# A change to a kernel

A Trainium2 kernel in raw Bass. Each change is traced through the code before it is run; then its result is given, and at the end why.

## The inputs

From the reference program:

~~~python
kernel_name = 'mk_xattn_ffn_d1_seqx_r4_665f51'
~~~

The reference program's inputs, by name, type and shape:

~~~text
x: float32 [16, 256, 256]
ctx_1024: float32 [16, 256, 256]
L0_xattn_Wq: float32 [256, 256]
L0_xattn_bq: float32 [256]
L0_xattn_Wk: float32 [256, 256]
L0_xattn_bk: float32 [256]
L0_xattn_Wv: float32 [256, 256]
L0_xattn_bv: float32 [256]
L0_ffn_Wg: float32 [256, 8]
L0_ffn_W1: float32 [8, 256, 1024]
L0_ffn_b1: float32 [8, 1024]
L0_ffn_W2: float32 [8, 1024, 256]
L0_ffn_b2: float32 [8, 256]
~~~

## The kernel

This version passes the check below. Parts that the changes do not touch are left out, as marked.

~~~python
import math
from contextlib import ExitStack
import numpy as np
import concourse.bass as bass
from concourse import mybir
F32 = mybir.dt.float32
F16 = mybir.dt.float16
BF16 = mybir.dt.bfloat16
I32 = mybir.dt.int32
ALU = mybir.AluOpType
ACT = mybir.ActivationFunctionType
AX = mybir.AxisListType
P = 128
def build(nc, x_d, ctx_d, wq_d, bq_d, wk_d, bk_d, wv_d, bv_d, wg_d, w1_d, b1_d, w2_d, b2_d, out_d):
    B, S, D = x_d.shape
    E, _, FF = w1_d.shape
    N = B * S
    K = max(N * 2 // E, 1)
    NT = N // P
    TP = 4
    NP = NT // TP
    PAIR = TP * P
    DC = D // P
    FC = FF // P
    KT = K // P
    SC = S // P
    EPS = 1e-5
    XS = 4.0
    AS = 16.0
    QS = XS * AS
    PS = 4096.0
    FS = 256.0
    SCORE = 1.0 / (QS * QS * math.sqrt(D))
    BITS = 30
    ROUNDS = BITS // 2
    UNROLL = 5
    HOTS = 4
    KEEP = 5
    SPLIT = 1
    NOWHERE = float(N)
    with ExitStack() as stack:
        def sb(name, shape, dt=F32):
            return stack.enter_context(nc.sbuf_tensor(name, shape, dt))
        def sem(name):
            return stack.enter_context(nc.semaphore(name))
        rows_d = nc.dram_tensor("rows_d", [N, D + E], F32).ap()
        ident = sb("ident", [P, P])
# ... lines 48 to 58 left out
        eps = sb("eps", [P, TP]); minus = sb("minus", [P, TP])
# ... lines 60 to 71 left out
        ctx = sb("ctx", [P, TP, D])
        xn = sb("xn", [P, TP, D])
        xn2 = sb("xn2", [P, TP, D])
        st1 = sb("st1", [P, TP, 6]); mv1 = sb("mv1", [P, TP, 2])
        rstd1 = sb("rstd1", [P, TP]); nmr1 = sb("nmr1", [P, TP])
        st2 = sb("st2", [P, TP, 6]); mv2 = sb("mv2", [P, TP, 2])
        rstd2 = sb("rstd2", [P, TP]); nmr2 = sb("nmr2", [P, TP])
        xT = [sb(f"xT{i}", [P, DC, PAIR], F16) for i in "hl"]
        cT = [sb(f"cT{i}", [P, DC, PAIR], F16) for i in "hl"]
        qT = [sb(f"qT{i}", [P, DC, PAIR], F16) for i in "hl"]
        kT = [sb(f"kT{i}", [P, DC, PAIR], F16) for i in "hl"]
        v = [sb(f"v{i}", [P, TP, D], F16) for i in "hl"]
        prob = sb("prob", [P, TP, S])
        pT = [sb(f"pT{i}", [P, SC, PAIR], F16) for i in "hl"]
# ... lines 86 to 88 left out
        logit = sb("logit", [P, NT, E])
        gate = sb("gate", [P, NT, E])
        HT = NT // 2
# ... lines 92 to 110 left out
        ids_s = sb("ids_s", [P, KT], I32)
        ex = sb("ex", [P, KT, D + E])
        ge = sb("ge", [P, KT])
        exT = [sb(f"exT{i}", [P, DC, K], F16) for i in "hl"]
        w1r = sb("w1r", [P, DC, FF]); w2r = sb("w2r", [P, FC, D])
        w1 = [sb(f"w1{i}", [P, DC, FF], F16) for i in "hl"]
        w2 = [sb(f"w2{i}", [P, FC, D], F16) for i in "hl"]
# ... lines 118 to 124 left out
        bank = [stack.enter_context(nc.psum_tensor(f"bank{i}", [P, 2, 512], F32)) for i in range(4)]
        A_, B_, C_, D_ = bank
        names = """ld_x0 ld_x1 ld_x2 ld_w ld_wg ld_b ld_bv ld_b2 ld_ctx const0 const1 const2 const3 and_s same_s
            w_hi_s w_lo_s b_tr b_col b_qk
            ln1_st ln1_mv ln1_eps ln1_rstd ln1_mr ln1_nmr xn_rdy xbv
            x_tr x_hi x_lo c_tr c_hi c_lo q_mm q_hi q_lo k_mm k_hi k_lo v_mm v_hi v_lo
            s_mm s_max s_nb s_exp s_ri s_ris p_tr p_hi p_lo o_mm o_ev
            ln2_st ln2_mv ln2_eps ln2_rstd ln2_mr ln2_nmr xn2_rdy st_x1 st_xn
            x2_tr x2_ev l_mm l_ev
            gate_r st_gate key_tr key_ev init_s srch_tr srch_cmp srch_mm srch_sel srch_base srch_step
            kq_s kq_mm above_s tot_s pref_mm pos_a pos_s split_i early_s
            lo_s hot_s hie_s hi_s val_s id_mm id_ev ids_s_ idss_s gat_a gat_b ge_s ex_tr ex_hi ex_lo
            ld_w1 ld_w2 w1_hi_s w1_lo_s w2_hi_s w2_lo_s b1e_s b2e_s
            h_mm h_hi h_lo y_mm y_t y_o sc_done tick_g tick_s""".split()
        s = {n: sem(n) for n in names}
        block = stack.enter_context(nc.Block())
        MID0, MID1 = 3, NP - 3
        def phase_a(engine, body):
            for n in range(MID0):
                body(n, n)
            with engine.Fori(MID0, MID1 + 1) as n:
                body(n, None)
            for n in range(MID1 + 1, NP + 2):
                body(n, n)
        def runs(n, k, shift):
            return k is None or 0 <= k - shift < NP
        def half(a, h):
            return a[:, :, h * 2 * P:(h + 1) * 2 * P]
        def by_half(b, h):
            return b[:, h, :].rearrange("p (c k) -> p c k", c=2)
        def tiles(n):
            return bass.ds(n * TP, TP)
        @block.sync
        def _(sp):
# ... lines 159 to 173 left out
            def body(n, k):
                if runs(n, k, -1):
                    sp.wait_ge(s["c_tr"], n + 1)
                    sp.dma_start(ctx[:, :, :], cv[:, tiles(n + 1), :]).then_inc(s["ld_ctx"], 16)
                if k == 0:
                    sp.dma_start(xres[:, 2 * TP:NT, :], xv[:, 2 * TP:NT, :]).then_inc(s["ld_x2"], 16)
                if k == 1:
                    for e in range(E):
                        sp.dma_start(b2_bc[:, e, :], b2_d[e, :].partition_broadcast(P)).then_inc(s["ld_b2"], 16)
                    sp.dma_start(w1r[:, :, :], w1_d[0].rearrange("(c p) f -> p c f", p=P)).then_inc(s["ld_w1"], 16)
                    sp.dma_start(w2r[:, :, :], w2_d[0].rearrange("(c p) f -> p c f", p=P)).then_inc(s["ld_w2"], 16)
                if runs(n, k, 2):
                    sp.wait_ge(s["xn2_rdy"], TP * (n - 1))
                    sp.dma_start(rv[:, tiles(n - 2), 0:D], xn2[:, :, :]).then_inc(s["st_xn"], 16)
                if runs(n, k, 1):
                    sp.wait_ge(s["o_ev"], TP * n)
                    sp.dma_start(ov[:, tiles(n - 1), :], xres[:, tiles(n - 1), :]).then_inc(s["st_x1"], 16)
            phase_a(sp, body)
            sp.wait_ge(s["gate_r"], 1)
            sp.dma_start(rv[:, :, D:D + E], gate[:, :, :]).then_inc(s["st_gate"], 16)
            with sp.Fori(1, E) as e:
                sp.wait_ge(s["w1_lo_s"], 4 * e)
                sp.dma_start(w1r[:, :, :], w1_d[bass.ds(e, 1)].rearrange("o (c p) f -> p (o c) f", p=P)).then_inc(s["ld_w1"], 16)
                sp.wait_ge(s["w2_lo_s"], 4 * e)
                sp.dma_start(w2r[:, :, :], w2_d[bass.ds(e, 1)].rearrange("o (c p) f -> p (o c) f", p=P)).then_inc(s["ld_w2"], 16)
            sp.wait_ge(s["sc_done"], 16 * KT * E)
            sp.wait_ge(s["st_x1"], 16 * NP)
            sp.wait_ge(s["st_xn"], 16 * NP)
            sp.wait_ge(s["st_gate"], 16)
        @block.gpsimd
        def _(pool):
            pool.memset(ident[:], 0.0).then_inc(s["const0"], 1)
            pool.memset(before16[:], 1.0).then_inc(s["const0"], 1)
            pool.memset(pick[:], 0.0).then_inc(s["const0"], 1)
# ... lines 208 to 214 left out
            pool.memset(mhalf[:], -0.5).then_inc(s["const1"], 1)
            pool.memset(eps[:], EPS).then_inc(s["const1"], 1)
            pool.memset(minus[:], -1.0).then_inc(s["const1"], 1)
            pool.memset(onesf[:], 1.0).then_inc(s["const1"], 1)
            def ln_scale(mv, rstd, nmr, a, c, tl):
                pool.tensor_tensor(rstd[:, tl], mv[:, tl, 1], eps[:, tl], ALU.add).then_inc(s[a + "_eps"], 1)
                pool.wait_ge(s[a + "_eps"], c + 1)
                pool.tensor_tensor(rstd[:, tl], rstd[:, tl], mhalf[:, tl], ALU.pow).then_inc(s[a + "_rstd"], 1)
                pool.wait_ge(s[a + "_rstd"], c + 1)
                pool.tensor_tensor(nmr[:, tl], mv[:, tl, 0], rstd[:, tl], ALU.mult).then_inc(s[a + "_mr"], 1)
                pool.wait_ge(s[a + "_mr"], c + 1)
                pool.tensor_tensor(nmr[:, tl], nmr[:, tl], minus[:, tl], ALU.mult).then_inc(s[a + "_nmr"], 1)
            def ln1(n, first=False):
                for h in range(2):
                    pool.wait_ge(s["ln1_mv"], TP * n + 2 * h + 2)
                    if not first and h == 0:
                        pool.wait_ge(s["xn_rdy"], TP * n)
                    ln_scale(mv1, rstd1, nmr1, "ln1", 2 * n + h, slice(2 * h, 2 * h + 2))
            def add_bv(n):
                pool.wait_ge(s["xn_rdy"], TP * (n + 1))
                pool.tensor_tensor(xres[:, tiles(n), :], xres[:, tiles(n), :], bv_bc[:], ALU.add).then_inc(s["xbv"], 1)
            pool.wait_ge(s["const1"], 6)
            ln1(0, True)
            pool.wait_ge(s["ld_bv"], 16 * TP)
            add_bv(0)
            def body(n, k):
                if runs(n, k, -1):
                    ln1(n + 1)
                    add_bv(n + 1)
                if runs(n, k, 1):
                    for h in range(2):
                        pool.wait_ge(s["ln2_mv"], TP * (n - 1) + 2 * h + 2)
                        if k != 1 and h == 0:
                            pool.wait_ge(s["xn2_rdy"], TP * (n - 1))
                        ln_scale(mv2, rstd2, nmr2, "ln2", 2 * (n - 1) + h, slice(2 * h, 2 * h + 2))
                if k == 1:
                    pool.iota(apart[:], [[1, P]], base=P, channel_multiplier=-1).then_inc(s["const2"], 1)
                    pool.iota(iota8[:], [[0, NT], [1, KT]], base=0, channel_multiplier=0,
                              allow_small_or_imprecise_dtypes=True).then_inc(s["const2"], 1)
                    pool.iota(tileno[:], [[1, NT], [0, KT]], base=0, channel_multiplier=0,
                              allow_small_or_imprecise_dtypes=True).then_inc(s["const2"], 1)
                    pool.iota(partno[:], [[0, 1]], base=0, channel_multiplier=1,
                              allow_small_or_imprecise_dtypes=True).then_inc(s["const2"], 1)
            phase_a(pool, body)
            pool.iota(iota16[:], [[1, P], [0, NT]], base=0, channel_multiplier=0,
                      allow_small_or_imprecise_dtypes=True).then_inc(s["const3"], 1)
            rows_out = out_d.rearrange("b s d -> (b s) d")
            def gather(e, first):
                pool.wait_ge(s["ids_s_"], e + 1)
                if not first:
                    pool.wait_ge(s["ex_tr"], 4 * e)
                    pool.wait_ge(s["ge_s"], e)
                    pool.wait_ge(s["tick_g"], e)
                pool.tensor_tensor(pool_tick[:, 0:1], eps[:, 0:1], eps[:, 0:1], ALU.add).then_inc(s["tick_g"], 1)
                for t in range(KT):
                    pool.indirect_dma_start(out=ex[:, t, :], out_offset=None, in_=rows_d,
                                            in_offset=bass.IndirectOffsetOnAxis(ap=ids[:, t:t + 1], axis=0)
                                            ).then_inc(s["gat_a"] if t < KT // 2 else s["gat_b"], 16)
            def scatter(e, first):
                if not first:
                    pool.wait_ge(s["sc_done"], 16 * KT * e)
                for t in range(KT):
                    pool.wait_ge(s["y_o"], KT * e + t + 1)
                    if not first:
                        pool.wait_ge(s["tick_s"], KT * (e - 1) + t + 1)
                    pool.tensor_tensor(pool_tick[:, t + 1:t + 2], eps[:, 0:1], eps[:, 0:1], ALU.add).then_inc(s["tick_s"], 1)
                    pool.indirect_dma_start(out=rows_out, out_offset=bass.IndirectOffsetOnAxis(ap=ids_s[:, t:t + 1], axis=0),
                                            in_=yo[:, t, :], in_offset=None, compute_op=ALU.add).then_inc(s["sc_done"], 16)
# ... lines 283 to 293 left out
        def _(act):
            def hi(dst, src, mm, done, count, scale=1.0, bias=0.0, func=ACT.Identity):
                act.wait_ge(s[mm], count)
                act.activation(dst, src, func, bias=bias, scale=scale).then_inc(s[done], 1)
            def apply_ln(dst, rstd, nmr, a, n, done):
                for t in range(TP):
                    if t % 2 == 0:
                        act.wait_ge(s[a + "_nmr"], 2 * n + t // 2 + 1)
                    act.activation(dst[:, t, :], xres[:, bass.ds(n * TP + t, 1), :].rearrange("p o d -> p (o d)"), ACT.Identity,
                                   bias=nmr[:, t:t + 1], scale=rstd[:, t:t + 1]).then_inc(s[done], 1)
            def w1_hi(e, c):
                act.activation(w1[0][:, c], w1r[:, c], ACT.Copy, scale=FS).then_inc(s["w1_hi_s"], 1)
            apply_ln(xn, rstd1, nmr1, "ln1", 0, "xn_rdy")
            act.wait_ge(s["ld_w"], 48)
            act.activation(w_hi[:], w_raw[:], ACT.Copy, scale=AS).then_inc(s["w_hi_s"], 1)
            hi(xT[0][:], D_[:], "x_tr", "x_hi", 1, scale=XS)
            act.wait_ge(s["b_tr"], 1)
            act.activation(bcol[:], A_[:, 1, 0:NB1 + 2 * DC], ACT.Copy).then_inc(s["b_col"], 1)
            hi(cT[0][:], C_[:], "c_tr", "c_hi", 1, scale=XS)
            act.wait_ge(s["b_qk"], 1)
            def x1_ln(n, k):
                if k != 2:
                    act.wait_ge(s["x2_tr"], 2 * (n - 2))
                    act.wait_ge(s["st_xn"], 16 * (n - 2))
                apply_ln(xn2, rstd2, nmr2, "ln2", n - 2, "xn2_rdy")
            def body(n, k):
                if runs(n, k, 0):
                    for c in range(DC):
                        act.wait_ge(s["q_mm"], DC * n + c + 1)
                        if k != 0 and c == 0:
                            act.wait_ge(s["s_mm"], 2 * n)
                        act.activation(qT[0][:, c, :], A_[:, c, :], ACT.Identity, bias=bqk[:, c:c + 1]).then_inc(s["q_hi"], 1)
                    for c in range(DC):
                        act.wait_ge(s["k_mm"], DC * n + c + 1)
                        act.activation(kT[0][:, c, :], D_[:, c, :], ACT.Identity, bias=bqk[:, DC + c:DC + c + 1]).then_inc(s["k_hi"], 1)
                if runs(n, k, 1):
                    if k != 1:
                        act.wait_ge(s["o_mm"], TP * (n - 1))
                    for h in range(2):
                        hi(half(pT[0], h), by_half(B_, h), "p_tr", "p_hi", 2 * (n - 1) + h + 1)
                if runs(n, k, 2):
                    x1_ln(n, k)
                if runs(n, k, -1):
                    act.wait_ge(s["x_tr"], n + 1)
                    apply_ln(xn, rstd1, nmr1, "ln1", n + 1, "xn_rdy")
                if runs(n, k, 0):
                    act.wait_ge(s["v_mm"], n + 1)
                    if k != 0:
                        act.wait_ge(s["o_mm"], TP * n)
                    act.activation(v[0][:], A_[:].rearrange("p a (b d) -> p (a b) d", d=D), ACT.Identity).then_inc(s["v_hi"], 1)
                if runs(n, k, 2):
                    for h in range(2):
                        act.wait_ge(s["x2_tr"], 2 * (n - 2) + h + 1)
                        if k != 2 and h == 0:
                            act.wait_ge(s["l_mm"], 2 * (n - 2))
                        act.activation(half(xn2T, h), by_half(C_, h), ACT.Copy).then_inc(s["x2_ev"], 1)
                if runs(n, k, -1):
                    hi(xT[0][:], D_[:], "x_tr", "x_hi", n + 2, scale=XS)
                    hi(cT[0][:], C_[:], "c_tr", "c_hi", n + 2, scale=XS)
                if k == NP:
                    act.wait_ge(s["ld_w1"], 16)
                    for c in range(DC):
                        w1_hi(0, c)
                if runs(n, k, 0):
                    if k != 0:
                        act.wait_ge(s["p_tr"], 2 * n)
                        act.wait_ge(s["s_ri"], n)
                    for t in range(TP):
                        if t % 2 == 0:
                            act.wait_ge(s["s_nb"], 2 * n + t // 2 + 1)
                        act.activation(prob[:, t, :], B_[:, t // 2, (t % 2) * S:(t % 2 + 1) * S], ACT.Exp,
                                       bias=nbias[:, t:t + 1], scale=SCORE,
                                       accum_out=rsum[:, t:t + 1]).then_inc(s["s_exp"], 1)
            phase_a(act, body)
            act.wait_ge(s["l_ev"], NP)
            act.activation(gate[:], logit[:], ACT.Sigmoid).then_inc(s["gate_r"], 1)
            act.wait_ge(s["key_tr"], 1)
            act.activation(keyT[:], A_[:, 0, 0:2 * P].rearrange("p (a b) -> p a b", a=2), ACT.Sigmoid).then_inc(s["key_ev"], 1)
            def ex_hi(e, i):
                act.wait_ge(s["ex_tr"], 4 * e + i + 1)
                act.activation(exT[0][:, i % 2, (i // 2) * 512:(i // 2 + 1) * 512], D_[:, i % 2, :],
                               ACT.Copy, scale=XS).then_inc(s["ex_hi"], 1)
            def layer1(e, first):
                act.wait_ge(s["b1e_s"], e + 1)
                if first:
                    act.activation(act_tick[:], eps[:, 0:1], ACT.Gelu)
                for u in range(2 * FC):
                    h, f = u // FC, u % FC
                    if first and u == SPLIT:
                        ex_hi(0, 2)
                        ex_hi(0, 3)
                    act.wait_ge(s["h_mm"], 2 * FC * e + u + 1)
                    src = bank[(u % 4) // 2][:, u % 2, :]
                    if not (first and u < 2):
                        act.wait_ge(s["h_lo"], 2 * FC * e + u - 1)
                    act.activation(g32[:, u % 2, :], src, ACT.Gelu, bias=b1e[:, f:f + 1],
                                   scale=1.0 / (XS * FS))
                    if not first and f == 0:
                        act.wait_ge(s["y_mm"], KT * (e - 1) + (KT // 2) * (h + 1))
                    act.activation(hid[0][:, f, h * 512:(h + 1) * 512], src, ACT.Gelu, bias=b1e[:, f:f + 1],
                                   scale=1.0 / (XS * FS)).then_inc(s["h_hi"], 1)
            def layer2(e, first, last):
                act.wait_ge(s["ge_s"], e + 1)
                if not first:
                    act.wait_ge(s["sc_done"], 16 * KT * e)
                if not last:
                    act.wait_ge(s["ld_w1"], 16 * (e + 2))
                for t in range(KT):
                    if not last and t < DC:
                        w1_hi(e + 1, t)
                    act.wait_ge(s["y_t"], KT * e + t + 1)
                    act.activation(yo[:, t, :], yt[:, t % 2, :], ACT.Copy, scale=ge[:, t:t + 1]).then_inc(s["y_o"], 1)
                    if not last and t < 4:
                        ex_hi(e + 1, t)
            for i in range(2):
                ex_hi(0, i)
            act.wait_ge(s["st_x1"], 16 * NP)
            layer1(0, True)
            layer2(0, True, False)
# ... lines 413 to 418 left out
        def _(dve):
            def stats(n, st, mv, a, h):
                dve.memset(dve_tick[:, 2 * h:2 * h + 1], 0.0)
                for t in (2 * h, 2 * h + 1):
                    dve.bn_stats(st[:, t, :], xres[:, bass.ds(n * TP + t, 1), :].rearrange("p o d -> p (o d)")).then_inc(s[a + "_st"], 1)
                dve.wait_ge(s[a + "_st"], TP * n + 2 * h + 2)
                dve.memset(dve_tick[:, 2 * h + 1:2 * h + 2], 0.0)
                for t in (2 * h, 2 * h + 1):
                    dve.bn_aggr(mv[:, t, :], st[:, t, :]).then_inc(s[a + "_mv"], 1)
            def lo(dst, src, hi_, ready, count, done, scale=None):
                dve.wait_ge(s[ready], count)
                if scale is None:
                    dve.tensor_tensor(dst, src, hi_, ALU.subtract).then_inc(s[done], 1)
                else:
                    dve.scalar_tensor_tensor(dst, src, scale, hi_, ALU.mult, ALU.subtract).then_inc(s[done], 1)
            def w1_lo(e, j):
                c, cols = j // 2, slice((j % 2) * (FF // 2), (j % 2 + 1) * (FF // 2))
                dve.wait_ge(s["w1_hi_s"], DC * e + c + 1)
                dve.scalar_tensor_tensor(w1[1][:, c, cols], w1r[:, c, cols], FS, w1[0][:, c, cols],
                                         ALU.mult, ALU.subtract).then_inc(s["w1_lo_s"], 1)
# ... lines 439 to 459 left out
            def x1_stats(n, k, h):
                if k != 1 and h == 0:
                    dve.wait_ge(s["ln2_nmr"], 2 * (n - 1))
                dve.wait_ge(s["o_ev"], TP * (n - 1) + 2 * h + 2)
                stats(n - 1, st2, mv2, "ln2", h)
            def body(n, k):
# ... lines 466 to 491 left out
                if runs(n, k, 1):
                    dve.wait_ge(s["xbv"], n)
                    dve.wait_ge(s["s_ris"], n)
                    for t in range(TP):
# ... lines 496 to 498 left out
                        dve.scalar_tensor_tensor(xt, B_[:, t // 2, (t % 2) * D:(t % 2 + 1) * D], rinvs[:, t:t + 1], xt,
                                                 ALU.mult, ALU.add).then_inc(s["o_ev"], 1)
                        if k == NP and t % 2 == 1:
                            x1_stats(n, k, t // 2)
# ... lines 503 to 505 left out
                    lo(xT[1][:], D_[:], xT[0][:], "x_hi", n + 2, "x_lo", XS)
                if runs(n, k, 2) and k not in (NP - 1, NP):
                    dve.wait_ge(s["l_mm"], 2 * (n - 1))
                    dve.tensor_copy(logit[:, tiles(n - 2), :].rearrange("p (h t) e -> p h (t e)", h=2),
                                    C_[:, :, 0:2 * E]).then_inc(s["l_ev"], 1)
                if runs(n, k, 1) and k != NP:
                    for h in range(2):
                        x1_stats(n, k, h)
                if runs(n, k, 2) and k == NP:
                    dve.wait_ge(s["l_mm"], 2 * (n - 1))
                    dve.tensor_copy(logit[:, tiles(n - 2), :].rearrange("p (h t) e -> p h (t e)", h=2),
                                    C_[:, :, 0:2 * E]).then_inc(s["l_ev"], 1)
                if k == NP:
                    for j in range(4):
                        w1_lo(0, j)
                    search_constants()
                if runs(n, k, 0):
                    for h in range(2):
                        tl = slice(2 * h, 2 * h + 2)
                        dve.wait_ge(s["s_mm"], 2 * n + h + 1)
                        dve.tensor_reduce(nmax[:, tl], B_[:, h, :].rearrange("p (b k) -> p b k", k=S), AX.X, ALU.max, negate=True).then_inc(s["s_max"], 1)
                        if k != 0 and h == 0:
                            dve.wait_ge(s["s_exp"], TP * n)
                        dve.wait_ge(s["s_max"], 2 * n + h + 1)
                        dve.tensor_scalar(nbias[:, tl], nmax[:, tl], SCORE, math.log(PS), ALU.mult, ALU.add).then_inc(s["s_nb"], 1)
                if runs(n, k, 2) and k == NP - 1:
                    dve.wait_ge(s["l_mm"], 2 * (n - 1))
                    dve.tensor_copy(logit[:, tiles(n - 2), :].rearrange("p (h t) e -> p h (t e)", h=2),
                                    C_[:, :, 0:2 * E]).then_inc(s["l_ev"], 1)
            phase_a(dve, body)
            dve.wait_ge(s["init_s"], 6)
            dve.wait_ge(s["key_ev"], 1)
# ... lines 538 to 577 left out
            def places(e, first):
                if not first:
                    dve.wait_ge(s["id_mm"], e)
                dve.tensor_copy(lo_e[:], loi[:, :, bass.ds(e, 1)].rearrange("p t o -> p (t o)")).then_inc(s["lo_s"], 1)
                dve.tensor_copy(hi_e[:], hii[:, :, bass.ds(e, 1)].rearrange("p t o -> p (t o)")).then_inc(s["hie_s"], 1)
                dve.wait_ge(s["hie_s"], e + 1)
                dve.tensor_tensor(inhi[:], iota8[:], hi_e[:, :].unsqueeze(2).broadcast_to([P, NT, KT]), ALU.is_equal).then_inc(s["hi_s"], 1)
                dve.wait_ge(s["hi_s"], e + 1)
                dve.tensor_tensor(val[:, :, 0, :], inhi[:], tileno[:], ALU.mult).then_inc(s["val_s"], 1)
                dve.tensor_scalar(val[:, :, 1, :], inhi[:], partno[:, 0:1], None, ALU.mult).then_inc(s["val_s"], 1)
                dve.wait_ge(s["lo_s"], e + 1)
            def onehot(k0, k1):
                dve.tensor_tensor(oneh[:, k0:k1, :], iota16[:, k0:k1, :], lo_e[:, :].unsqueeze(1).broadcast_to([P, k1 - k0, NT]),
                                  ALU.is_equal).then_inc(s["hot_s"], 1)
            def read_list(e, first, from_=D_):
                dve.wait_ge(s["id_mm"], e + 1)
                if not first:
                    dve.wait_ge(s["ids_s_"], e)
                dve.tensor_copy(idp[:], from_[:, 0, 0:2 * KT].rearrange("p (a t) -> p a t", a=2)).then_inc(s["id_ev"], 1)
            def ids_of(e, first):
                dve.wait_ge(s["id_ev"], e + 1)
                if not first:
                    dve.wait_ge(s["idss_s"], e)
                dve.scalar_tensor_tensor(ids[:], idp[:, 0, :], float(P), idp[:, 1, :], ALU.mult, ALU.add).then_inc(s["ids_s_"], 1)
            def keep(e, first):
                dve.wait_ge(s["gat_a"], 8 * KT * (e + 1))
                dve.wait_ge(s["gat_b"], 8 * KT * (e + 1))
                if not first:
                    dve.wait_ge(s["y_o"], KT * e)
                    dve.wait_ge(s["sc_done"], 16 * KT * e)
                dve.tensor_copy(ids_s[:], ids[:]).then_inc(s["idss_s"], 1)
                dve.tensor_copy(ge[:], ex[:, :, bass.ds(D + e, 1)].rearrange("p t o -> p (t o)")).then_inc(s["ge_s"], 1)
                dve.tensor_copy(b2e[:], b2_bc[:, bass.ds(e, 1), :].rearrange("p o d -> p (o d)")).then_inc(s["b2e_s"], 1)
            def b1_of(e, first):
                if not first:
                    dve.wait_ge(s["h_hi"], 2 * FC * e)
                dve.tensor_copy(b1e[:], bcol[:, bass.ds(e * FC, FC)]).then_inc(s["b1e_s"], 1)
            def w2_split(e, j, first):
                rows = slice(j * (FC // 4), (j + 1) * (FC // 4))
                if j == 0:
                    dve.wait_ge(s["ld_w2"], 16 * (e + 1))
                    if not first:
                        dve.wait_ge(s["y_mm"], KT * e)
                dve.tensor_scalar(w2[0][:, rows], w2r[:, rows], FS, None, ALU.mult).then_inc(s["w2_hi_s"], 1)
                dve.wait_ge(s["w2_hi_s"], 4 * e + j + 1)
                dve.scalar_tensor_tensor(w2[1][:, rows], w2r[:, rows], FS, w2[0][:, rows],
                                         ALU.mult, ALU.subtract).then_inc(s["w2_lo_s"], 1)
            def ex_lo(e, i):
                dve.wait_ge(s["ex_hi"], 4 * e + i + 1)
                span = slice((i // 2) * 512, (i // 2 + 1) * 512)
                dve.scalar_tensor_tensor(exT[1][:, i % 2, span], D_[:, i % 2, :], XS, exT[0][:, i % 2, span],
                                         ALU.mult, ALU.subtract).then_inc(s["ex_lo"], 1)
            def expert(e, first, next1, next2):
                b1_of(e, first)
                if not first and next1:
                    read_list(e + 1, False, D_)
                for u in range(2 * FC):
                    h, f = u // FC, u % FC
                    if first and u == SPLIT:
                        ex_lo(0, 2)
                        ex_lo(0, 3)
                        read_list(1, False, C_)
                    dve.wait_ge(s["h_hi"], 2 * FC * e + u + 1)
                    dve.tensor_tensor(hid[1][:, f, h * 512:(h + 1) * 512], g32[:, u % 2, :], hid[0][:, f, h * 512:(h + 1) * 512],
                                      ALU.subtract).then_inc(s["h_lo"], 1)
                    if u % 2 and u // 2 < 4:
                        w2_split(e, u // 2, first)
                    if u == KEEP:
                        keep(e, first)
                        if next1:
                            ids_of(e + 1, False)
                for t in range(KT):
                    dve.wait_ge(s["y_mm"], KT * e + t + 1)
                    if t == 0:
                        dve.wait_ge(s["b2e_s"], e + 1)
                    if not (first and t < 2):
                        dve.wait_ge(s["y_o"], KT * e + t - 1)
                    dve.scalar_tensor_tensor(yt[:, t % 2, :], C_[:, t % 2, 0:D], 1.0 / FS, b2e[:],
                                             ALU.mult, ALU.add).then_inc(s["y_t"], 1)
                    if next1 and t < 4:
                        w1_lo(e + 1, t)
                        ex_lo(e + 1, t)
                    if next2:
                        if t == 0:
                            places(e + 2, False)
                        elif t >= KT - 1 - HOTS:
                            if t < KT - 1:
                                j = t - (KT - 1 - HOTS)
                                onehot(P // HOTS * j, P // HOTS * (j + 1))
            def onehots():
                for j in range(HOTS):
                    onehot(P // HOTS * j, P // HOTS * (j + 1))
# ... lines 670 to 675 left out
            places(1, False)
            onehots()
            dve.wait_ge(s["ld_b2"], 16 * E)
            for i in range(2):
                ex_lo(0, i)
            expert(0, True, True, True)
            with dve.Fori(1, E - 2) as e:
                expert(e, False, True, True)
# ... lines 684 to 686 left out
        def _(pe):
            def pairs(out, lhs, rhs, chunks):
                terms = [(a, b, c) for c in range(chunks) for a, b in ((0, 0), (0, 1), (1, 0))]
                for i, (a, b, c) in enumerate(terms):
                    last = pe.matmul(out, lhs(a, c), rhs(b, c), start=i == 0, stop=i == len(terms) - 1)
                return last
            def transposes(out, src, t0, t1):
                for t in range(t0, t1):
                    for c in range(DC):
                        last = pe.transpose(out[:, c, t * P:(t + 1) * P], src[:, t, c * P:(c + 1) * P], ident[:])
                return last
            def x_transposes(n):
                for h in range(2):
                    pe.wait_ge(s["xn_rdy"], TP * n + 2 * h + 2)
                    last = transposes(D_, xn, 2 * h, 2 * h + 2)
                last.then_inc(s["x_tr"], 1)
            def half_T(out, src, h):
                for t in range(2):
                    for c in range(2):
                        last = pe.transpose(out[:, h, (2 * c + t) * P:(2 * c + t + 1) * P],
                                            src[:, 2 * h + t, c * P:(c + 1) * P], ident[:])
                return last
# ... lines 709 to 713 left out
            NR = NB1 + 2 * DC
# ... lines 715 to 729 left out
            def transpose_p(n, k):
                for h in range(2):
                    pe.wait_ge(s["s_exp"], TP * (n - 1) + 2 * h + 2)
                    half_T(B_, prob, h).then_inc(s["p_tr"], 1)
            def project_v(n, k):
                pe.wait_ge(s["q_lo"], DC * (n + 1))
                for t in range(TP):
                    last = pairs(A_[:, t // 2, (t % 2) * D:(t % 2 + 1) * D], lambda a, d: cT[a][:, d, t * P:(t + 1) * P],
                                 lambda b, d: wsp[b][:, 2, d, :], DC)
                last.then_inc(s["v_mm"], 1)
            def attend(n, k):
                pe.wait_ge(s["v_lo"], n)
                for t in range(TP):
                    if t % 2 == 0:
                        pe.wait_ge(s["p_lo"], 2 * (n - 1) + t // 2 + 1)
                    pairs(B_[:, t // 2, (t % 2) * D:(t % 2 + 1) * D], lambda a, c: pT[a][:, c, t * P:(t + 1) * P],
                          lambda b, c: v[b][:, (t // SC) * SC + c, :], SC).then_inc(s["o_mm"], 1)
            def transpose_x1(n, k):
                if k is not None and k >= NP:
                    pe.wait_ge(s["l_ev"], n - 2)
                for h in range(2):
                    pe.wait_ge(s["xn2_rdy"], TP * (n - 2) + 2 * h + 2)
                    half_T(C_, xn2, h).then_inc(s["x2_tr"], 1)
            def transpose_x(n, k):
                pe.wait_ge(s["k_lo"], DC * (n + 1))
                x_transposes(n + 1)
# ... lines 756 to 777 left out
            def transpose_ctx(n, k):
                pe.wait_ge(s["ld_ctx"], 16 * (n + 2))
                if k is None or k >= 2:
                    pe.wait_ge(s["l_ev"], n - 1)
                transposes(C_, ctx, 0, TP).then_inc(s["c_tr"], 1)
            def body(n, k):
                if runs(n, k, 0):
                    project_qk(n, k)
                if runs(n, k, 1):
                    transpose_p(n, k)
                if runs(n, k, 0):
                    project_v(n, k)
                if runs(n, k, 1):
                    attend(n, k)
                if runs(n, k, 2):
                    transpose_x1(n, k)
                if runs(n, k, -1):
                    transpose_x(n, k)
                if runs(n, k, 2) and k != NP - 1:
                    router(n, k)
                if runs(n, k, 0):
                    score(n, k)
                if k == NP - 1:
                    router(n, k)
                if runs(n, k, -1):
                    transpose_ctx(n, k)
# ... lines 804 to 825 left out
            def list_of(e, first, to=D_):
                pe.wait_ge(s["val_s"], 2 * (e + 1))
                if not first:
                    pe.wait_ge(s["id_ev"], e)
                pe.wait_ge(s["hot_s"], HOTS * (e + 1))
                for t in range(NT):
                    last = pe.matmul(to[:, 0, 0:2 * KT], oneh[:, :, t], val[:, t].rearrange("p a j -> p (a j)"),
                                     start=t == 0, stop=t == NT - 1)
                last.then_inc(s["id_mm"], 1)
            def rows_T(e, i):
                pe.wait_ge(s["gat_a"] if i < 2 else s["gat_b"], 8 * KT * (e + 1))
                if i >= 2:
                    pe.wait_ge(s["ex_lo"], 4 * e + i - 1)
                for j in range(4):
                    last = pe.transpose(D_[:, i % 2, j * P:(j + 1) * P], ex[:, (i // 2) * 4 + j, (i % 2) * P:(i % 2 + 1) * P], ident[:])
                last.then_inc(s["ex_tr"], 1)
            def expert(e, first, next1, next2):
                pe.wait_ge(s["w1_lo_s"], 4 * (e + 1))
                for u in range(2 * FC):
                    h, f = u // FC, u % FC
                    if first and u == SPLIT:
                        rows_T(0, 2)
                        rows_T(0, 3)
                        list_of(1, False, C_)
                    if f == 0:
                        pe.wait_ge(s["ex_lo"], 4 * e + 2 * (h + 1))
                    if not (first and u < 4):
                        pe.wait_ge(s["h_hi"], 2 * FC * e + u - 3)
                    pairs(bank[(u % 4) // 2][:, u % 2, :], lambda a, c: w1[a][:, c, f * P:(f + 1) * P],
                          lambda b, c: exT[b][:, c, h * 512:(h + 1) * 512], DC).then_inc(s["h_mm"], 1)
                pe.wait_ge(s["w2_lo_s"], 4 * (e + 1))
                for t in range(KT):
                    if t % (KT // 2) == 0:
                        pe.wait_ge(s["h_lo"], 2 * FC * e + FC * (t // (KT // 2) + 1))
                    if not (first and t < 2):
                        pe.wait_ge(s["y_t"], KT * e + t - 1)
                    pairs(C_[:, t % 2, 0:D], lambda a, f: hid[a][:, f, t * P:(t + 1) * P],
                          lambda b, f: w2[b][:, f, :], FC).then_inc(s["y_mm"], 1)
                    if next1 and t < 4:
                        if t == 0:
                            pe.wait_ge(s["id_ev"], e + 2)
                        rows_T(e + 1, t)
                if next2:
                    pe.wait_ge(s["ex_lo"], 4 * (e + 2))
                    list_of(e + 2, False)
            pe.wait_ge(s["l_ev"], NP)
            list_of(0, True)
            pe.wait_ge(s["id_ev"], 1)
            for i in range(2):
                rows_T(0, i)
            expert(0, True, True, True)
            with pe.Fori(1, E - 2) as e:
                expert(e, False, True, True)
            expert(E - 2, False, True, False)
            expert(E - 1, False, False, False)
INS = ["x", "ctx_1024", "L0_xattn_Wq", "L0_xattn_bq", "L0_xattn_Wk", "L0_xattn_bk", "L0_xattn_Wv", "L0_xattn_bv",
       "L0_ffn_Wg", "L0_ffn_W1", "L0_ffn_b1", "L0_ffn_W2", "L0_ffn_b2"]
def kernel(**inputs):
# ... lines 884 to 887 left out
    for name in INS:
        a = np.ascontiguousarray(inputs[name])
        arrays[f"in_{name}"] = a
        args.append(nc.dram_tensor(f"in_{name}", a.shape, mybir.dt.from_np(a.dtype), kind="ExternalInput").ap())
    out = nc.dram_tensor("out", inputs["x"].shape, F32, kind="ExternalOutput").ap()
# ... lines 893 to 896 left out
~~~

## The check

Each version is built for the chip and then run in the instruction-level simulator with its race detector on. The run must end, and the outputs must be finite and agree with the reference within bounds. A version can fail by a data race, a semaphore race, a deadlock, NaN or inf, wrong values, a read of memory that it has not written, or a refusal by the build. The simulator fills memory that was never written with NaN and refuses most reads of bytes that still belong to an earlier tile.

## Change 1, to the kernel above

~~~diff
--- before.py
+++ after.py
@@ -72,6 +72,7 @@
         ctx = sb("ctx", [P, TP, D])
         xn = sb("xn", [P, TP, D])
         xn2 = sb("xn2", [P, TP, D])
+        xrow = sb("xrow", [P, TP, 2, D], F16)
         st1 = sb("st1", [P, TP, 6]); mv1 = sb("mv1", [P, TP, 2])
         rstd1 = sb("rstd1", [P, TP]); nmr1 = sb("nmr1", [P, TP])
         st2 = sb("st2", [P, TP, 6]); mv2 = sb("mv2", [P, TP, 2])
@@ -111,7 +112,8 @@
         ids_s = sb("ids_s", [P, KT], I32)
         ex = sb("ex", [P, KT, D + E])
         ge = sb("ge", [P, KT])
-        exT = [sb(f"exT{i}", [P, DC, K], F16) for i in "hl"]
+        ex16 = ex[:].bitcast(F16)
+        exT = sb("exT", [P, 2 * DC, K], F16)
         w1r = sb("w1r", [P, DC, FF]); w2r = sb("w2r", [P, FC, D])
         w1 = [sb(f"w1{i}", [P, DC, FF], F16) for i in "hl"]
         w2 = [sb(f"w2{i}", [P, FC, D], F16) for i in "hl"]
@@ -129,11 +131,11 @@
             ln1_st ln1_mv ln1_eps ln1_rstd ln1_mr ln1_nmr xn_rdy xbv
             x_tr x_hi x_lo c_tr c_hi c_lo q_mm q_hi q_lo k_mm k_hi k_lo v_mm v_hi v_lo
             s_mm s_max s_nb s_exp s_ri s_ris p_tr p_hi p_lo o_mm o_ev
-            ln2_st ln2_mv ln2_eps ln2_rstd ln2_mr ln2_nmr xn2_rdy st_x1 st_xn
+            ln2_st ln2_mv ln2_eps ln2_rstd ln2_mr ln2_nmr xn2_rdy row_hi row_lo st_x1 st_xn
             x2_tr x2_ev l_mm l_ev
             gate_r st_gate key_tr key_ev init_s srch_tr srch_cmp srch_mm srch_sel srch_base srch_step
             kq_s kq_mm above_s tot_s pref_mm pos_a pos_s split_i early_s
-            lo_s hot_s hie_s hi_s val_s id_mm id_ev ids_s_ idss_s gat_a gat_b ge_s ex_tr ex_hi ex_lo
+            lo_s hot_s hie_s hi_s val_s id_mm id_ev ids_s_ idss_s gat_a gat_b ge_s ext_a ext_b
             ld_w1 ld_w2 w1_hi_s w1_lo_s w2_hi_s w2_lo_s b1e_s b2e_s
             h_mm h_hi h_lo y_mm y_t y_o sc_done tick_g tick_s""".split()
         s = {n: sem(n) for n in names}
@@ -183,19 +185,32 @@
                     sp.dma_start(w1r[:, :, :], w1_d[0].rearrange("(c p) f -> p c f", p=P)).then_inc(s["ld_w1"], 16)
                     sp.dma_start(w2r[:, :, :], w2_d[0].rearrange("(c p) f -> p c f", p=P)).then_inc(s["ld_w2"], 16)
                 if runs(n, k, 2):
-                    sp.wait_ge(s["xn2_rdy"], TP * (n - 1))
-                    sp.dma_start(rv[:, tiles(n - 2), 0:D], xn2[:, :, :]).then_inc(s["st_xn"], 16)
+                    sp.wait_ge(s["row_lo"], n - 1)
+                    sp.dma_start(rv[:, tiles(n - 2), 0:D], xrow[:].rearrange("p t a d -> p t (a d)").bitcast(F32)).then_inc(s["st_xn"], 16)
                 if runs(n, k, 1):
                     sp.wait_ge(s["o_ev"], TP * n)
                     sp.dma_start(ov[:, tiles(n - 1), :], xres[:, tiles(n - 1), :]).then_inc(s["st_x1"], 16)
             phase_a(sp, body)
             sp.wait_ge(s["gate_r"], 1)
             sp.dma_start(rv[:, :, D:D + E], gate[:, :, :]).then_inc(s["st_gate"], 16)
-            with sp.Fori(1, E) as e:
+            def rows_T(e, first):
+                for h, (gat, ext) in enumerate((("gat_a", "ext_a"), ("gat_b", "ext_b"))):
+                    sp.wait_ge(s[gat], 8 * KT * (e + 1))
+                    if not first:
+                        sp.wait_ge(s["h_mm"], 2 * FC * (e - 1) + FC * (h + 1))
+                    for t in range(h * KT // 2, (h + 1) * KT // 2):
+                        sp.dma_start_transpose(exT[:, :, t * P:(t + 1) * P], ex16[:, t, 0:2 * D]).then_inc(s[ext], 16)
+            def next_w1(e):
                 sp.wait_ge(s["w1_lo_s"], 4 * e)
-                sp.dma_start(w1r[:, :, :], w1_d[bass.ds(e, 1)].rearrange("o (c p) f -> p (o c) f", p=P)).then_inc(s["ld_w1"], 16)
+                sp.dma_start(w1r[:, :, :], w1_d[e].rearrange("(c p) f -> p c f", p=P)).then_inc(s["ld_w1"], 16)
+            next_w1(1)
+            rows_T(0, True)
+            for e in range(1, E):
                 sp.wait_ge(s["w2_lo_s"], 4 * e)
-                sp.dma_start(w2r[:, :, :], w2_d[bass.ds(e, 1)].rearrange("o (c p) f -> p (o c) f", p=P)).then_inc(s["ld_w2"], 16)
+                sp.dma_start(w2r[:, :, :], w2_d[e].rearrange("(c p) f -> p c f", p=P)).then_inc(s["ld_w2"], 16)
+                rows_T(e, False)
+                if e + 1 < E:
+                    next_w1(e + 1)
             sp.wait_ge(s["sc_done"], 16 * KT * E)
             sp.wait_ge(s["st_x1"], 16 * NP)
             sp.wait_ge(s["st_xn"], 16 * NP)
@@ -217,7 +232,10 @@
             pool.memset(minus[:], -1.0).then_inc(s["const1"], 1)
             pool.memset(onesf[:], 1.0).then_inc(s["const1"], 1)
             def ln_scale(mv, rstd, nmr, a, c, tl):
-                pool.tensor_tensor(rstd[:, tl], mv[:, tl, 1], eps[:, tl], ALU.add).then_inc(s[a + "_eps"], 1)
+                if a == "ln1":
+                    pool.tensor_tensor(rstd[:, tl], mv[:, tl, 1], eps[:, tl], ALU.add).then_inc(s["ln1_eps"], 1)
+                else:
+                    pool.tensor_scalar(rstd[:, tl], mv[:, tl, 1], EPS, 1.0 / (XS * XS), ALU.add, ALU.mult).then_inc(s["ln2_eps"], 1)
                 pool.wait_ge(s[a + "_eps"], c + 1)
                 pool.tensor_tensor(rstd[:, tl], rstd[:, tl], mhalf[:, tl], ALU.pow).then_inc(s[a + "_rstd"], 1)
                 pool.wait_ge(s[a + "_rstd"], c + 1)
@@ -237,9 +255,19 @@
             ln1(0, True)
             pool.wait_ge(s["ld_bv"], 16 * TP)
             add_bv(0)
+            def split_rows(n, k):
+                pool.wait_ge(s["xn2_rdy"], TP * (n - 1))
+                if k != 2:
+                    pool.wait_ge(s["st_xn"], 16 * (n - 2))
+                pool.tensor_copy(xrow[:, :, 0, :], xn2[:]).then_inc(s["row_hi"], 1)
+                pool.wait_ge(s["row_hi"], n - 1)
+                pool.tensor_tensor(xrow[:, :, 1, :], xn2[:], xrow[:, :, 0, :], ALU.subtract).then_inc(s["row_lo"], 1)
             def body(n, k):
                 if runs(n, k, -1):
                     ln1(n + 1)
+                if runs(n, k, 2) and k != NP:
+                    split_rows(n, k)
+                if runs(n, k, -1):
                     add_bv(n + 1)
                 if runs(n, k, 1):
                     for h in range(2):
@@ -247,6 +275,8 @@
                         if k != 1 and h == 0:
                             pool.wait_ge(s["xn2_rdy"], TP * (n - 1))
                         ln_scale(mv2, rstd2, nmr2, "ln2", 2 * (n - 1) + h, slice(2 * h, 2 * h + 2))
+                if k == NP:
+                    split_rows(n, k)
                 if k == 1:
                     pool.iota(apart[:], [[1, P]], base=P, channel_multiplier=-1).then_inc(s["const2"], 1)
                     pool.iota(iota8[:], [[0, NT], [1, KT]], base=0, channel_multiplier=0,
@@ -255,14 +285,16 @@
                               allow_small_or_imprecise_dtypes=True).then_inc(s["const2"], 1)
                     pool.iota(partno[:], [[0, 1]], base=0, channel_multiplier=1,
                               allow_small_or_imprecise_dtypes=True).then_inc(s["const2"], 1)
-            phase_a(pool, body)
+            for n in range(NP + 2):
+                body(n, n)
             pool.iota(iota16[:], [[1, P], [0, NT]], base=0, channel_multiplier=0,
                       allow_small_or_imprecise_dtypes=True).then_inc(s["const3"], 1)
             rows_out = out_d.rearrange("b s d -> (b s) d")
             def gather(e, first):
                 pool.wait_ge(s["ids_s_"], e + 1)
                 if not first:
-                    pool.wait_ge(s["ex_tr"], 4 * e)
+                    pool.wait_ge(s["ext_a"], 8 * KT * e)
+                    pool.wait_ge(s["ext_b"], 8 * KT * e)
                     pool.wait_ge(s["ge_s"], e)
                     pool.wait_ge(s["tick_g"], e)
                 pool.tensor_tensor(pool_tick[:, 0:1], eps[:, 0:1], eps[:, 0:1], ALU.add).then_inc(s["tick_g"], 1)
@@ -314,7 +346,7 @@
             def x1_ln(n, k):
                 if k != 2:
                     act.wait_ge(s["x2_tr"], 2 * (n - 2))
-                    act.wait_ge(s["st_xn"], 16 * (n - 2))
+                    act.wait_ge(s["row_lo"], n - 2)
                 apply_ln(xn2, rstd2, nmr2, "ln2", n - 2, "xn2_rdy")
             def body(n, k):
                 if runs(n, k, 0):
@@ -369,19 +401,12 @@
             act.activation(gate[:], logit[:], ACT.Sigmoid).then_inc(s["gate_r"], 1)
             act.wait_ge(s["key_tr"], 1)
             act.activation(keyT[:], A_[:, 0, 0:2 * P].rearrange("p (a b) -> p a b", a=2), ACT.Sigmoid).then_inc(s["key_ev"], 1)
-            def ex_hi(e, i):
-                act.wait_ge(s["ex_tr"], 4 * e + i + 1)
-                act.activation(exT[0][:, i % 2, (i // 2) * 512:(i // 2 + 1) * 512], D_[:, i % 2, :],
-                               ACT.Copy, scale=XS).then_inc(s["ex_hi"], 1)
             def layer1(e, first):
                 act.wait_ge(s["b1e_s"], e + 1)
                 if first:
                     act.activation(act_tick[:], eps[:, 0:1], ACT.Gelu)
                 for u in range(2 * FC):
                     h, f = u // FC, u % FC
-                    if first and u == SPLIT:
-                        ex_hi(0, 2)
-                        ex_hi(0, 3)
                     act.wait_ge(s["h_mm"], 2 * FC * e + u + 1)
                     src = bank[(u % 4) // 2][:, u % 2, :]
                     if not (first and u < 2):
@@ -403,10 +428,6 @@
                         w1_hi(e + 1, t)
                     act.wait_ge(s["y_t"], KT * e + t + 1)
                     act.activation(yo[:, t, :], yt[:, t % 2, :], ACT.Copy, scale=ge[:, t:t + 1]).then_inc(s["y_o"], 1)
-                    if not last and t < 4:
-                        ex_hi(e + 1, t)
-            for i in range(2):
-                ex_hi(0, i)
             act.wait_ge(s["st_x1"], 16 * NP)
             layer1(0, True)
             layer2(0, True, False)
@@ -506,15 +527,15 @@
                     lo(xT[1][:], D_[:], xT[0][:], "x_hi", n + 2, "x_lo", XS)
                 if runs(n, k, 2) and k not in (NP - 1, NP):
                     dve.wait_ge(s["l_mm"], 2 * (n - 1))
-                    dve.tensor_copy(logit[:, tiles(n - 2), :].rearrange("p (h t) e -> p h (t e)", h=2),
-                                    C_[:, :, 0:2 * E]).then_inc(s["l_ev"], 1)
+                    dve.tensor_scalar(logit[:, tiles(n - 2), :].rearrange("p (h t) e -> p h (t e)", h=2),
+                                      C_[:, :, 0:2 * E], 1.0 / XS, None, ALU.mult).then_inc(s["l_ev"], 1)
                 if runs(n, k, 1) and k != NP:
                     for h in range(2):
                         x1_stats(n, k, h)
                 if runs(n, k, 2) and k == NP:
                     dve.wait_ge(s["l_mm"], 2 * (n - 1))
-                    dve.tensor_copy(logit[:, tiles(n - 2), :].rearrange("p (h t) e -> p h (t e)", h=2),
-                                    C_[:, :, 0:2 * E]).then_inc(s["l_ev"], 1)
+                    dve.tensor_scalar(logit[:, tiles(n - 2), :].rearrange("p (h t) e -> p h (t e)", h=2),
+                                      C_[:, :, 0:2 * E], 1.0 / XS, None, ALU.mult).then_inc(s["l_ev"], 1)
                 if k == NP:
                     for j in range(4):
                         w1_lo(0, j)
@@ -530,8 +551,8 @@
                         dve.tensor_scalar(nbias[:, tl], nmax[:, tl], SCORE, math.log(PS), ALU.mult, ALU.add).then_inc(s["s_nb"], 1)
                 if runs(n, k, 2) and k == NP - 1:
                     dve.wait_ge(s["l_mm"], 2 * (n - 1))
-                    dve.tensor_copy(logit[:, tiles(n - 2), :].rearrange("p (h t) e -> p h (t e)", h=2),
-                                    C_[:, :, 0:2 * E]).then_inc(s["l_ev"], 1)
+                    dve.tensor_scalar(logit[:, tiles(n - 2), :].rearrange("p (h t) e -> p h (t e)", h=2),
+                                      C_[:, :, 0:2 * E], 1.0 / XS, None, ALU.mult).then_inc(s["l_ev"], 1)
             phase_a(dve, body)
             dve.wait_ge(s["init_s"], 6)
             dve.wait_ge(s["key_ev"], 1)
@@ -622,11 +643,6 @@
                 dve.wait_ge(s["w2_hi_s"], 4 * e + j + 1)
                 dve.scalar_tensor_tensor(w2[1][:, rows], w2r[:, rows], FS, w2[0][:, rows],
                                          ALU.mult, ALU.subtract).then_inc(s["w2_lo_s"], 1)
-            def ex_lo(e, i):
-                dve.wait_ge(s["ex_hi"], 4 * e + i + 1)
-                span = slice((i // 2) * 512, (i // 2 + 1) * 512)
-                dve.scalar_tensor_tensor(exT[1][:, i % 2, span], D_[:, i % 2, :], XS, exT[0][:, i % 2, span],
-                                         ALU.mult, ALU.subtract).then_inc(s["ex_lo"], 1)
             def expert(e, first, next1, next2):
                 b1_of(e, first)
                 if not first and next1:
@@ -634,8 +650,6 @@
                 for u in range(2 * FC):
                     h, f = u // FC, u % FC
                     if first and u == SPLIT:
-                        ex_lo(0, 2)
-                        ex_lo(0, 3)
                         read_list(1, False, C_)
                     dve.wait_ge(s["h_hi"], 2 * FC * e + u + 1)
                     dve.tensor_tensor(hid[1][:, f, h * 512:(h + 1) * 512], g32[:, u % 2, :], hid[0][:, f, h * 512:(h + 1) * 512],
@@ -656,7 +670,6 @@
                                              ALU.mult, ALU.add).then_inc(s["y_t"], 1)
                     if next1 and t < 4:
                         w1_lo(e + 1, t)
-                        ex_lo(e + 1, t)
                     if next2:
                         if t == 0:
                             places(e + 2, False)
@@ -676,8 +689,6 @@
             places(1, False)
             onehots()
             dve.wait_ge(s["ld_b2"], 16 * E)
-            for i in range(2):
-                ex_lo(0, i)
             expert(0, True, True, True)
             with dve.Fori(1, E - 2) as e:
                 expert(e, False, True, True)
@@ -832,27 +843,18 @@
                     last = pe.matmul(to[:, 0, 0:2 * KT], oneh[:, :, t], val[:, t].rearrange("p a j -> p (a j)"),
                                      start=t == 0, stop=t == NT - 1)
                 last.then_inc(s["id_mm"], 1)
-            def rows_T(e, i):
-                pe.wait_ge(s["gat_a"] if i < 2 else s["gat_b"], 8 * KT * (e + 1))
-                if i >= 2:
-                    pe.wait_ge(s["ex_lo"], 4 * e + i - 1)
-                for j in range(4):
-                    last = pe.transpose(D_[:, i % 2, j * P:(j + 1) * P], ex[:, (i // 2) * 4 + j, (i % 2) * P:(i % 2 + 1) * P], ident[:])
-                last.then_inc(s["ex_tr"], 1)
             def expert(e, first, next1, next2):
                 pe.wait_ge(s["w1_lo_s"], 4 * (e + 1))
                 for u in range(2 * FC):
                     h, f = u // FC, u % FC
                     if first and u == SPLIT:
-                        rows_T(0, 2)
-                        rows_T(0, 3)
                         list_of(1, False, C_)
                     if f == 0:
-                        pe.wait_ge(s["ex_lo"], 4 * e + 2 * (h + 1))
+                        pe.wait_ge(s["ext_b" if h else "ext_a"], 8 * KT * (e + 1))
                     if not (first and u < 4):
                         pe.wait_ge(s["h_hi"], 2 * FC * e + u - 3)
                     pairs(bank[(u % 4) // 2][:, u % 2, :], lambda a, c: w1[a][:, c, f * P:(f + 1) * P],
-                          lambda b, c: exT[b][:, c, h * 512:(h + 1) * 512], DC).then_inc(s["h_mm"], 1)
+                          lambda b, c: exT[:, DC * b + c, h * 512:(h + 1) * 512], DC).then_inc(s["h_mm"], 1)
                 pe.wait_ge(s["w2_lo_s"], 4 * (e + 1))
                 for t in range(KT):
                     if t % (KT // 2) == 0:
@@ -861,18 +863,10 @@
                         pe.wait_ge(s["y_t"], KT * e + t - 1)
                     pairs(C_[:, t % 2, 0:D], lambda a, f: hid[a][:, f, t * P:(t + 1) * P],
                           lambda b, f: w2[b][:, f, :], FC).then_inc(s["y_mm"], 1)
-                    if next1 and t < 4:
-                        if t == 0:
-                            pe.wait_ge(s["id_ev"], e + 2)
-                        rows_T(e + 1, t)
                 if next2:
-                    pe.wait_ge(s["ex_lo"], 4 * (e + 2))
                     list_of(e + 2, False)
             pe.wait_ge(s["l_ev"], NP)
             list_of(0, True)
-            pe.wait_ge(s["id_ev"], 1)
-            for i in range(2):
-                rows_T(0, i)
             expert(0, True, True, True)
             with pe.Fori(1, E - 2) as e:
                 expert(e, False, True, True)
~~~

### Trace

1. The hunks in order:
   - `xrow` is new, [P, 4, 2, D] F16.
   - `exT` becomes one F16 tensor [P, 2*DC, K], and `ex16` is a F16 view of `ex`.
   - Semaphores: `row_hi row_lo ext_a ext_b` come in, `ex_tr ex_hi ex_lo` go.
   - SP: the row store reads `xrow`; `rows_T` issues DMA transposes; the expert loop is unrolled.
   - Pool: ln2 scale carries XS; `split_rows` is new; phase A is unrolled; `gather` waits on `ext_a` and `ext_b`.
   - ACT: `x1_ln` waits on `row_lo`; `ex_hi` goes.
   - DVE: logits are scaled by 1/XS; `ex_lo` goes.
   - PE: `rows_T` and its waits go; layer 1 reads `exT[:, DC*b+c]`.

2. Sizes. The slices `h * 512` over K give K=1024, KT=8, and `2*P` columns with `i % 2` give DC=2, D=256. `xrow` is 4*2*256*2 = 4096 bytes per partition. `exT` stays at 4*1024*2 = 8192 bytes, the sum of the old two. Net growth is 4 KiB. The total cannot be formed, because many allocations are in left-out lines, so space remains a small open risk. One more semaphore name in total is added.

3. Are the values right? `tensor_scalar(rstd, var, EPS, 1/(XS*XS), add, mult)` gives (var+eps)/16; the power -0.5 then gives 4*rstd. `nmr` is built from the same rstd, so `xn2` is 4 times the normalised row. The router sees 4x, and all three `l_ev` copies multiply by 1/XS, exactly 0.25. The three branches cover k not in (NP-1, NP), k==NP and k==NP-1, so none is left unscaled. Layer 1's Gelu scale is `1/(XS*FS)`, and exT formerly carried XS through `ex_hi`; now the row carries it. The scaling agrees.

4. Layout. `xrow` per row is hi[0:256] then lo[0:256] in F16, 1024 bytes, viewed as 256 F32 words, which equals `rv[..., 0:D]`. The gather moves these bytes uncast into `ex[:, t, 0:256]`. `ex16[:, t, 0:512]` has four 128-column blocks: hi c0, hi c1, lo c0, lo c1. Transposed into `exT[:, 0:4, tP:(t+1)P]`, block index is 2*a+c, and PE reads `DC*b+c`. Matches. Could a pair of halves read as F32 be NaN? An all-ones F32 exponent needs the upper half's own F16 exponent to be 31, meaning inf; 4 times a normalised value does not reach that.

5. Legality of the transpose. The Trainium skill's DMA page asks for HWDGE, an SBUF destination, a 2-byte dtype, partitions in multiples of 16 and 32-byte alignment. SP issues it, dtype is F16, 128 partitions; each t block starts at t*256 bytes in `exT`. The `ex` row is (256+E)*4 bytes, a multiple of 32 for E a multiple of 8. E is 8, the first dimension of `L0_ffn_W1`. That page also warns of corruption when two transposing streams are in flight; here SP is the only printed transposing stream, and the gather issued by Pool does not transpose.

6. `split_rows` counts. First trip n=2: waits `xn2_rdy` >= 4, ACT's `x1_ln(2)` makes exactly 4. The copy raises `row_hi` to 1, the wait is `n-1` = 1, then the subtract raises `row_lo` to 1. SP body 2 waits `row_lo` >= 1. Trip n=3: `xn2_rdy` >= 8 and `st_xn` >= 16, so the old `xrow` has left before it is overwritten. ACT `x1_ln(3)` waits `row_lo` >= 1, so both Pool reads of the old `xn2` are done; PE's reads are covered by `x2_tr` >= 2. Last, n=NP+1: `xn2_rdy` >= 4*NP, `st_xn` >= 16*(NP-1), and `row_lo` ends at NP. At k==NP the early call is excluded and the late one runs once.

7. Can Pool now block the loop? In body n, Pool waits for `x1_ln(n)` before `add_bv(n+1)`. ACT issues `x1_ln(n)` before `apply_ln(xn, ..., n+1)`, and `add_bv(n+1)` already waited for the latter. `x1_ln(n)` needs `ln2_nmr` for block n-2, made by Pool in body n-1. The `st_xn` wait needs SP body n-1, whose earlier wait is `c_tr` >= n, a transpose from PE body n-2. No printed cycle. At k==NP `split_rows` comes after ln2(NP-1), which needs `o_ev` from DVE and `xn2_rdy` from `x1_ln(NP)`; neither needs `row_lo` of that block. The router, score and part of the DVE body are left out and not guessed at.

8. Pool neighbours. Skill text on GPSIMD warns that Q7 cores are unordered between instructions; the subtract reads the same partitions and still waits on `row_hi`. `rstd2` is rewritten only after `xn2_rdy` >= 4*(n-1). The unrolled `body` gets Python integers, which satisfy `k == 1`, `k != 2` and `k == NP`.

9. SP after phase A. `next_w1(1)` waits `w1_lo_s` >= 4, from DVE at k==NP. `rows_T(0)` waits `gat_a` >= 64 and `gat_b` >= 64, four gathers of 16 each. At e=1: `w2_lo_s` >= 4 comes from expert 0, u=1..7. `rows_T(1)` needs gather(1), which needs `ids_s_` >= 2 (DVE expert 0, u=5), `ext_a`, `ext_b` >= 64 and `ge_s` >= 1. Then `next_w1(2)` waits `w1_lo_s` >= 8, DVE in layer 2 of expert 0; its `w1_hi` needs `ld_w1` >= 32, from `next_w1(1)`. Does layer 2 of expert 0 need anything later on SP? It needs `ld_w2` >= 16, loaded at k==1. Middle, e=2: `w2_lo_s` >= 8 comes from expert 1's layer 1, which needs `ext` 128 from `rows_T(1)` and w1 of expert 1. Last, e=E-1: no `next_w1`; its rows need only expert E-2. The chain advances. Pool's gather/scatter order is left out.

10. Hazards on `exT` and `ex`. `rows_T(e)` half h waits `h_mm` >= 2*FC*(e-1)+FC*(h+1): expert e-1's matmuls over those 512 columns are complete. PE waits 64*(e+1) on `ext_a` or `ext_b`, the full sum of four 16s per expert, so no partial completion passes. Increments of expert e+1 cannot arrive sooner, since they wait on PE's `h_mm` of expert e. Gather(e+1) waits for both transposed halves and for DVE's `ge` copy.

11. Removed waits on PE. D_ now holds only lists in the expert phase. `list_of(e+2)` writes D_ after `id_ev` >= e+2, so list e+1 was read; list 2 follows list 0 in D_, read at `id_ev` 1. `list_of(1, False, C_)` at u=1 waits `id_ev` >= 1 and `val_s` >= 4. The first y product into C_ waits `h_lo` >= FC, and DVE issues `read_list(1, False, C_)` before `h_lo` of u=1 in its FIFO. The skill's Vector page warns that the queue alone does not cover read-after-write; this is DVE reading before PE overwrites, and the later instruction's completion follows the earlier one's start and drain. The first A_ matmul lies behind `ext_a`, itself behind gather, `ids_s_` and the whole search.

12. Removed waits on ACT and DVE. `w1_hi(e+1, t)` overwrites w1[0] after ACT's own `h_mm` waits for all of expert e; `w1_lo` follows `w1_hi_s`. `h_mm` u waits `h_hi`, unchanged. No surviving printed line names `ex_tr`, `ex_hi` or `ex_lo`.

13. Weighing. No failure was found. The riskiest new access is the DMA transpose into `exT` while PE may still read expert e-1, closed by `sp.wait_ge(s["h_mm"], 2 * FC * (e - 1) + FC * (h + 1))`. What remains open is build acceptance of the three-dimensional transpose output, the unformed space total, and the left-out parts named in steps 7 and 9. The forecast is a pass.

Verdict before the run: it passes the check (chance of passing: 80 in 100).

### Result

The version passed the check. It also gave the right result on a Trainium2 chip.

## Why change 1 passed

A near version was refused by the build:

~~~text
ValueError: I-344: Engine Pool is invalid for TensorScalarPtr instruction. Must be DVE. A scalar_tensor_tensor runs only on the Vector engine (DVE), and the compiler refuses the program. Use nc.vector.scalar_tensor_tensor
  line 287, in _: phase_a(pool, body)
  line 146, in phase_a: body(n, n)
  line 268, in body: split_rows(n, k)
  line 263, in split_rows: pool.scalar_tensor_tensor(xrow[:, :, 1, :], xn2[:], XS, xrow[:, :, 0, :], ALU.mult, ALU.subtract).then_inc(s["row_lo"], 1)
~~~

From that version to this one (the hunks that bear on the fault; 2 others are left out):

~~~diff
--- before.py
+++ after.py
@@ -235,5 +233,8 @@
             pool.memset(onesf[:], 1.0).then_inc(s["const1"], 1)
             def ln_scale(mv, rstd, nmr, a, c, tl):
-                pool.tensor_tensor(rstd[:, tl], mv[:, tl, 1], eps[:, tl], ALU.add).then_inc(s[a + "_eps"], 1)
+                if a == "ln1":
+                    pool.tensor_tensor(rstd[:, tl], mv[:, tl, 1], eps[:, tl], ALU.add).then_inc(s["ln1_eps"], 1)
+                else:
+                    pool.tensor_scalar(rstd[:, tl], mv[:, tl, 1], EPS, 1.0 / (XS * XS), ALU.add, ALU.mult).then_inc(s["ln2_eps"], 1)
                 pool.wait_ge(s[a + "_eps"], c + 1)
                 pool.tensor_tensor(rstd[:, tl], rstd[:, tl], mhalf[:, tl], ALU.pow).then_inc(s[a + "_rstd"], 1)
@@ -259,7 +260,7 @@
                 if k != 2:
                     pool.wait_ge(s["st_xn"], 16 * (n - 2))
-                pool.tensor_scalar(xrow[:, :, 0, :], xn2[:], XS, 1.0, ALU.mult, ALU.mult).then_inc(s["row_hi"], 1)
+                pool.tensor_copy(xrow[:, :, 0, :], xn2[:]).then_inc(s["row_hi"], 1)
                 pool.wait_ge(s["row_hi"], n - 1)
-                pool.scalar_tensor_tensor(xrow[:, :, 1, :], xn2[:], XS, xrow[:, :, 0, :], ALU.mult, ALU.subtract).then_inc(s["row_lo"], 1)
+                pool.tensor_tensor(xrow[:, :, 1, :], xn2[:], xrow[:, :, 0, :], ALU.subtract).then_inc(s["row_lo"], 1)
             def body(n, k):
                 if runs(n, k, -1):
@@ -526,6 +528,6 @@
                 if runs(n, k, 2) and k not in (NP - 1, NP):
                     dve.wait_ge(s["l_mm"], 2 * (n - 1))
-                    dve.tensor_copy(logit[:, tiles(n - 2), :].rearrange("p (h t) e -> p h (t e)", h=2),
-                                    C_[:, :, 0:2 * E]).then_inc(s["l_ev"], 1)
+                    dve.tensor_scalar(logit[:, tiles(n - 2), :].rearrange("p (h t) e -> p h (t e)", h=2),
+                                      C_[:, :, 0:2 * E], 1.0 / XS, None, ALU.mult).then_inc(s["l_ev"], 1)
                 if runs(n, k, 1) and k != NP:
                     for h in range(2):
@@ -533,6 +535,6 @@
                 if runs(n, k, 2) and k == NP:
                     dve.wait_ge(s["l_mm"], 2 * (n - 1))
-                    dve.tensor_copy(logit[:, tiles(n - 2), :].rearrange("p (h t) e -> p h (t e)", h=2),
-                                    C_[:, :, 0:2 * E]).then_inc(s["l_ev"], 1)
+                    dve.tensor_scalar(logit[:, tiles(n - 2), :].rearrange("p (h t) e -> p h (t e)", h=2),
+                                      C_[:, :, 0:2 * E], 1.0 / XS, None, ALU.mult).then_inc(s["l_ev"], 1)
                 if k == NP:
                     for j in range(4):
@@ -550,6 +552,6 @@
                 if runs(n, k, 2) and k == NP - 1:
                     dve.wait_ge(s["l_mm"], 2 * (n - 1))
-                    dve.tensor_copy(logit[:, tiles(n - 2), :].rearrange("p (h t) e -> p h (t e)", h=2),
-                                    C_[:, :, 0:2 * E]).then_inc(s["l_ev"], 1)
+                    dve.tensor_scalar(logit[:, tiles(n - 2), :].rearrange("p (h t) e -> p h (t e)", h=2),
+                                      C_[:, :, 0:2 * E], 1.0 / XS, None, ALU.mult).then_inc(s["l_ev"], 1)
             phase_a(dve, body)
             dve.wait_ge(s["init_s"], 6)
~~~

The easiest place to break was the split of the rows on Pool, where the factor `XS` must be applied and a high and a low F16 half formed. The near version formed the low half with `pool.scalar_tensor_tensor(xrow[:, :, 1, :], xn2[:], XS, xrow[:, :, 0, :], ALU.mult, ALU.subtract)`. The build refused that line: "Engine Pool is invalid for TensorScalarPtr instruction. Must be DVE." The rule comes from the message.

The passing version needs no scale in the split. `pool.tensor_scalar(rstd[:, tl], mv[:, tl, 1], EPS, 1.0 / (XS * XS), ALU.add, ALU.mult)` divides variance plus eps by 16, so the power -0.5 gives 4 times rstd. `nmr` is built from that rstd, and `xn2` is already 4 times the normalised row. The halves then need only `pool.tensor_copy` and `pool.tensor_tensor(..., ALU.subtract)`, which the build accepted on Pool.

The router now sees the factor too, and all three `l_ev` copies remove it with `1.0 / XS`. Layer 1 keeps `scale=1.0 / (XS * FS)`.

Ordering holds by the code: `row_hi` separates copy and subtract, `st_xn` guards `xrow`, `row_lo` guards `xn2`, and `h_mm` guards `exT` against the DMA transposes.

The trace in hindsight. The forecast was right, but the near version's risk was not tested: step 8 looked at Pool's ordering, and no step asked whether Pool may run the new split and scale instructions. Step 3 settled the scaling, steps 6 and 10 the buffer reuse.

Step 4 is false in "exponent 31, meaning inf": eight set F32 exponent bits also set the top three F16 mantissa bits, so the upper half would be an F16 NaN; its conclusion stands.

The result settles the space total and the three-dimensional transpose output. Step 7 left the router, score and part of the DVE body open, and step 9 left Pool's gather and scatter order open.

To carry over. When new arithmetic is placed on Pool, check each instruction form against what that engine accepts; a scale folded into an earlier factor must be undone at every other reader, here the three logit copies.
